# A change to a kernel

A Trainium2 kernel in raw Bass. Each change is traced through the code before it is run; then its result is given, and at the end why.

## The inputs

From the reference program:

~~~python
kernel_name = 'mk_recurrent_d2_jaxref_r8_09d4a2'
~~~

The reference program's inputs, by name, type and shape:

~~~text
L0_attn_x: float32 [1, 1024, 256]
L0_attn_wq: float32 [256, 16, 128]
L0_attn_wk: float32 [256, 16, 128]
L0_attn_wv: float32 [256, 16, 128]
L0_attn_wo: float32 [16, 128, 256]
L0_attn_q_scale: float32 [128]
L0_attn_k_scale: float32 [128]
L0_ffn_router_w: float32 [32, 256]
L0_ffn_e_bias: float32 [32]
L0_ffn_W_gate: float32 [32, 256, 128]
L0_ffn_W_up: float32 [32, 256, 128]
L0_ffn_W_down: float32 [32, 128, 256]
L0_ffn_shared_gate: float32 [256, 256]
L0_ffn_shared_up: float32 [256, 256]
L0_ffn_shared_down: float32 [256, 256]
L1_attn_Wq: float32 [256, 128]
L1_attn_Wk: float32 [256, 128]
L1_attn_Wkg1: float32 [256, 16]
L1_attn_Wkg2: float32 [16, 128]
L1_attn_bkg2: float32 [128]
L1_attn_Wv: float32 [256, 256]
L1_attn_Wg: float32 [256, 256]
L1_attn_bg: float32 [256]
L1_attn_Wo: float32 [256, 256]
L1_attn_ln1_w: float32 [256]
L1_attn_ln2_w: float32 [256]
L1_attn_W1: float32 [256, 704]
L1_attn_W3: float32 [256, 704]
L1_attn_W2: float32 [704, 256]
L1_ffn_router_w: float32 [256, 64]
L1_ffn_router_bias: float32 [64]
L1_ffn_wg: float32 [64, 256, 64]
L1_ffn_wu: float32 [64, 256, 64]
L1_ffn_wd: float32 [64, 64, 256]
L1_ffn_swg: float32 [2, 256, 256]
L1_ffn_swu: float32 [2, 256, 256]
L1_ffn_swd: float32 [2, 256, 256]
~~~

## The kernel

This version passes the check below. Parts that the changes do not touch are left out, as marked.

~~~python
import concourse.bass as bass
import numpy as np
from concourse import mybir
from contextlib import ExitStack
F32 = mybir.dt.float32
F16 = mybir.dt.float16
I32 = mybir.dt.int32
U32 = mybir.dt.uint32
ALU = mybir.AluOpType
ACT = mybir.ActivationFunctionType
AX = mybir.AxisListType
P = 128
T = 1024
NT = T // P
D = 256
DC = D // P
HALF = 512
LN_EPS = 1e-5
X_TILES = 2
H, HD = 16, 128
RMS_EPS0 = 1e-6
WSCALE = 64.0
E0, NG0, GE0, TKG0, K0, I0 = 32, 8, 4, 3, 4, 128
CAP = int(np.ceil(1.25 * T / E0))
# ... lines 25 to 31 left out
HID = 704
E1, F1, K1 = 64, 64, 4
# ... lines 34 to 36 left out
WINDOWS = OVER + E1
# ... lines 38 to 41 left out
        self.engine, self.done, self.count = engine, done, 0
# ... lines 43 to 53 left out
    env.update(ident=ident, ident16=ident16)
    done = env["sem"]("ident_done")
# ... lines 56 to 65 left out
    chain(pool.affine_select(out=out, in_=out, compare_op=ALU.is_ge, fill=0.0, base=first, pattern=pattern,
                             channel_multiplier=channel_multiplier))
    chain(pool.affine_select(out=out, in_=out, compare_op=ALU.is_ge, fill=0.0, base=width - 1 - first,
                             pattern=[[-step, n] for step, n in pattern], channel_multiplier=-channel_multiplier))
# ... lines 70 to 72 left out
    steps = sb("steps", [P, CAP], F32)
    slot_expert = sb("slot_expert", [P, ST, E0], F32)
    env.update(ones16=ones16, upper16=upper16, steps=steps, slot_expert=slot_expert)
    done = env["sem"]("masks_done")
    def fill(pool):
        chain = Chain(pool, done)
        chain(pool.memset(ones16[:, :], 1.0))
        chain(pool.affine_select(out=upper16[:, :], in_=ones16[:, :], compare_op=ALU.is_gt, fill=0.0,
                                 base=0, pattern=[[1, P]], channel_multiplier=-1))
# ... lines 82 to 88 left out
    env.update(spread=spread, gather_h=gather_h)
    done = env["sem"]("head_masks_done")
    def fill(pool):
        chain = Chain(pool, done)
# ... lines 93 to 95 left out
def layer_norm(nc, env, tag, x, xn, xnT, interleaved=False, loads=None, side=None, stats=None,
               squares=None):
    sem, ident, psum = env["sem"], env["ident"], env["psum"]
# ... lines 99 to 164 left out
    sem, psum, ident = env["sem"], env["psum"], env["ident"]
    xnT, ones16, upper16, steps = env["xnT"], env["ones16"], env["upper16"], env["steps"]
# ... lines 167 to 169 left out
        def tmp(name, shape, dt=F32):
            return local.enter_context(nc.sbuf_tensor("r0_" + name, shape, dt))
# ... lines 172 to 183 left out
        w3 = [tmp(f"w{i}", [P, 2, D]) for i in range(3)]
        sg, up = tmp("sg", [P, 2, HALF]), tmp("up", [P, 2, HALF])
        w3_loaded = [sem(f"r0_w3_{i}") for i in range(3)]
        wT_ready, wT_done, gu_ready, silu_done, up_done, h_ready = (sem("r0_" + s) for s in ("wT", "wTd", "gu", "si", "up", "h"))
        loaded = [sem("r0_ld0"), sem("r0_ld1")]
        member_ready, gathered, xg_done, ws_ready, wm_done = (sem("r0_" + s) for s in ("me", "ga", "xg", "ws", "wm"))
# ... lines 190 to 193 left out
        sel_ready, pos_ready, dve_done = (sem("r0_" + s) for s in ("sel", "pos", "dve"))
# ... lines 195 to 374 left out
def experts0(nc, env):
    sem, psum, xg_h, xg_l, yT, wf, loaded = (env[k] for k in ("sem", "psum", "xg_h", "xg_l", "yT", "wf", "expert_loaded"))
    w_h, w_l, w_ready, xnT = (env[k] for k in ("w_h", "w_l", "w_ready", "xnT"))
    with ExitStack() as local:
        def tmp(name, shape, dt=F32):
            return local.enter_context(nc.sbuf_tensor("e0_" + name, shape, dt))
        BANKS = 4
        sg, hf = ([tmp(f"{n}{b}", [P, CAP]) for b in range(BANKS)] for n in ("sg", "hf"))
        h_h, h_l = ([tmp(f"{n}{b}", [P, CAP], F16) for b in range(BANKS)] for n in ("hh", "hl"))
        wh_ready, gu_ready, silu_done, h_ready, hh_ready, hl_ready, y_ready, y_done, x_high = (
            sem("e0_" + s) for s in ("nwh", "gu", "si", "h", "hh", "hl", "y", "yd", "xh"))
# ... lines 386 to 403 left out
                def gate_up(i, b):
                    pe.wait_ge(w_ready, EB * i + b + 1)
                    slots = bass.ds((EB * i + b) * CAP, CAP)
                    for j in range(2):
                        out = psum[:, b % BANKS, j * CAP:(j + 1) * CAP]
                        for c in range(DC):
                            wh, wl = w_h[b][:, DC * j + c, :], w_l[b][:, DC * j + c, :]
                            pe.matmul(out, wh, xg_h[:, c, slots], start=(c == 0), stop=False)
                            pe.matmul(out, wh, xg_l[:, c, slots], start=False, stop=False)
                            last = pe.matmul(out, wl, xg_h[:, c, slots], start=False, stop=(c == DC - 1))
                    last.then_inc(gu_ready, 1)
# ... lines 415 to 427 left out
                def silu(i, b):
                    act.wait_ge(gu_ready, EB * i + b + 1)
                    act.activation(sg[b % BANKS][:, :], psum[:, b % BANKS, 0:CAP], ACT.Silu,
                                   scale=1.0 / WSCALE).then_inc(silu_done, 1)
# ... lines 432 to 441 left out
                def hidden(i, b):
                    dve.wait_ge(silu_done, EB * i + b + 1)
                    dve.scalar_tensor_tensor(hf[b % BANKS][:, :], psum[:, b % BANKS, CAP:2 * CAP], 1.0 / WSCALE,
                                             sg[b % BANKS][:, :], ALU.mult, ALU.mult).then_inc(h_ready, 1)
                def hidden_low(i, b):
                    dve.wait_ge(hh_ready, EB * i + b + 1)
                    dve.tensor_tensor(h_l[b % BANKS][:, :], hf[b % BANKS][:, :], h_h[b % BANKS][:, :],
                                      ALU.subtract).then_inc(hl_ready, 1)
# ... lines 450 to 466 left out
    sem, psum, ident, ident16 = (env[k] for k in ("sem", "psum", "ident", "ident16"))
# ... lines 468 to 470 left out
        def tmp(name, shape, dt=F32):
            return local.enter_context(nc.sbuf_tensor("c0_" + name, shape, dt))
        yw_h, yw_l = tmp("yw_h", [P, ST, D], F16), tmp("yw_l", [P, ST, D], F16)
        turned = [tmp(f"turned{b}", [P, ST, P], F16) for b in range(2)]
        y_ready, yh_done, yl_done, m_ready, m_done, o_ready, o_done = (
            sem("c1_" + s) for s in ("y", "yh", "yl", "m", "md", "o", "od"))
# ... lines 477 to 541 left out
        def tmp(name, shape, dt=F32):
            return local.enter_context(nc.sbuf_tensor(name, shape, dt))
# ... lines 544 to 567 left out
        sem = env["sem"]
# ... lines 569 to 581 left out
        flat, high, low = (x[b][:, :, :, :].rearrange("p c j d -> p (c j d)") for x in (self.wf, self.w_h, self.w_l))
# ... lines 583 to 596 left out
class SplitWeights:
    GU, DN = 2 * DC * F1, D
    WIDTH = 2 * GU + DN
    WO, W1, W3, W2, SHARED = 0, H * D, H * D + DC * HID, H * D + 2 * DC * HID, H * D + 2 * DC * HID + 6 * D
    REST = SHARED + 3 * DC * P * (SH1 // P)
    RESTS = REST // WIDTH
    def __init__(self, nc, env, w, tmp):
        sem = env["sem"]
        self.w = w
        self.sources = [w["L1_ffn_" + k] for k in ("wg", "wu", "wd")]
        self.gu, self.dn, self.rest = env["split_gu"], env["split_dn"], env["split_rest"]
# ... lines 608 to 611 left out
        self.high, self.scaled, self.ready = (sem("e1_" + s) for s in ("ph", "pc", "pr"))
# ... lines 613 to 617 left out
        for at, name in ((self.W1, "L1_attn_W1"), (self.W3, "L1_attn_W3")):
# ... lines 619 to 632 left out
        for at, size, source, rows in self.columns:
# ... lines 634 to 664 left out
        whole = self.wf[b][:, :]
        lift = self.lift.to_broadcast([P, self.WIDTH])
        high, low = self.halves[b][:, 0, :], self.halves[b][:, 1, :]
# ... lines 668 to 697 left out
def attention0(nc, env, w):
    sem, psum, ident = env["sem"], env["psum"], env["ident"]
    xT_h, xT_l, oT_h, oT_l = (env[k] for k in ("xT_h", "xT_l", "oT_h", "oT_l"))
    SIDE = [("qk", 0), ("qk", 1), ("qk", 2), ("qk", 3), ("v", 0), ("v", 1),
# ... lines 702 to 706 left out
    VB = 3
# ... lines 708 to 710 left out
    S_BANK, O_BANK, RING = 0, 6, (4, 5, 7)
# ... lines 712 to 749 left out
        def tmp(name, shape, dt=F32):
            return local.enter_context(nc.sbuf_tensor("a0_" + name, shape, dt))
# ... lines 752 to 1137 left out
class Router1:
    def __init__(self, nc, env, w, keep):
        sem, self.psum = env["sem"], env["psum"]
# ... lines 1141 to 1146 left out
        self.out_slot = keep("r1_oslot", [P, NT, K1], U32)
# ... lines 1148 to 1158 left out
        self.count = self.psum[:, 6, 0:E1]
    def work_buffers(self, tmp, xnT):
        self.xnT = xnT
        self.rw, self.bias = tmp("rw", [P, DC, E1]), tmp("bias", [P, E1])
        self.es, self.er = (tmp(n, [P, NT, E1 + 8]) for n in ("r1_es", "r1_er"))
        self.best, self.named = tmp("best", [P, NT, 8]), tmp("named", [P, NT, 8])
        self.shifted, self.top = tmp("shifted", [P, NT, E1]), tmp("top", [P, NT])
        self.sel16 = tmp("sel16", [P, NT, E1], F16)
        self.ones16, self.upper16 = tmp("ones16", [P, P], F16), tmp("upper16", [P, P], F16)
        self.ones, self.experts, self.row = tmp("ones", [P, E1]), tmp("experts", [OVER, E1]), tmp("row", [1, P])
        self.rank, self.reach = tmp("rank", [OVER, 1]), tmp("reach", [OVER, 1])
        self.upto = tmp("upto", [P, E1])
        self.extra, self.extra_upto, self.extra_before = (tmp(n, [P, E1]) for n in ("extra", "extra_upto", "extra_before"))
        self.mine, self.part = (tmp(n, [OVER, E1]) for n in ("mine", "part"))
        self.found = tmp("found", [OVER, 2])
# ... lines 1174 to 1185 left out
        chain = Chain(pool, self.masks_done)
        chain(pool.memset(self.ones16[:, :], 1.0))
        chain(pool.affine_select(out=self.upper16[:, :], in_=self.ones16[:, :], compare_op=ALU.is_gt, fill=0.0,
                                 base=0, pattern=[[1, P]], channel_multiplier=-1))
# ... lines 1190 to 1215 left out
        self.chain = chain = Chain(dve, self.dve_done)
# ... lines 1217 to 1228 left out
        chain, upto, start1, key = self.chain, self.upto[:, :], self.start1[:, :], self.key[:, :, :]
# ... lines 1230 to 1238 left out
    def find_windows(self, dve):
        chain, some = self.chain, slice(0, OVER)
        start1 = self.start1[some, :]
        extra, extra_upto, before, mine, part = (
# ... lines 1243 to 1250 left out
        extra_upto, before = self.extra_upto[some, :], self.extra_before[some, :]
# ... lines 1252 to 1260 left out
        dve.tensor_scalar(self.main_offset[:, :], self.start1[0:1, :], -1.0, None, ALU.add).then_inc(self.table_ready, 1)
    def place_outputs(self, dve, chain, late, part):
# ... lines 1263 to 1277 left out
    def mix(self, dve, chain, part):
        sel, prob, total = self.sel[:, :, :], self.prob[:, :, :], self.total[:, :]
        if part == 1:
            chain(dve.tensor_tensor(prob, prob, sel, ALU.mult))
        chain(dve.reduce_sum(total, prob, AX.X))
        chain(dve.reciprocal(total, total))
        chain(dve.tensor_tensor(prob, prob, bcast(total, 2, E1), ALU.mult))
    def share_out(self, dve, chain, equal, share, k):
        key, prob = self.out_key[:, :, :], self.prob[:, :, :]
        chain(dve.tensor_tensor(equal, key, bcast(self.best_out[:, :, k], 2, E1), ALU.is_equal))
        chain(dve.tensor_tensor(equal, equal, prob, ALU.mult))
# ... lines 1289 to 1294 stand in the diff
        self.source = env["split_rest"][:, :, SplitWeights.SHARED:]
        self.weights = keep("s1_w", [P, 2, self.QUARTERS, 3 * DC, P], F16)
        self.loaded = sem("s1_ld")
        (self.gu_ready, self.silu_done, self.up_done, self.h_ready, self.hh_ready, self.hl_ready, self.y_ready, self.y_done) = (
# ... lines 1299 to 1305 stand in the diff
        q, half = k // 2, k % 2
        if k == 0:
            pe.wait_ge(self.loaded, 16)
        if k >= 2:
            pe.wait_ge(self.up_done, k - 1)
        cols = slice(half * HALF, (half + 1) * HALF)
        for j in range(2):
            out = self.psum[:, 4 + 2 * half + j, :]
            for c in range(DC):
                wh, wl = (self.weights[:, part, q, DC * j + c, :] for part in range(2))
                pe.matmul(out, wh, self.xT_h[:, c, cols], start=(c == 0), stop=False)
                pe.matmul(out, wh, self.xT_l[:, c, cols], start=False, stop=False)
# ... lines 1318 to 1339 stand in the diff
            pe.wait_ge(self.y_done, n - 3)
        half, cols = n // 4, slice((n % 4) * P, (n % 4 + 1) * P)
        out = self.psum[:, 4 + n % 4, 0:D]
        for q in range(self.QUARTERS):
            hh, hl = self.h_h[2 * q + half][:, cols], self.h_l[2 * q + half][:, cols]
            wh, wl = (self.weights[:, part, q, 2 * DC:, :].rearrange("p c d -> p (c d)") for part in range(2))
            pe.matmul(out, hh, wh, start=(q == 0), stop=False)
            pe.matmul(out, hl, wh, start=False, stop=False)
            last = pe.matmul(out, hh, wl, start=False, stop=(q == self.QUARTERS - 1))
        last.then_inc(self.y_ready, 1)
    def down_done(self, act, n, out):
        act.wait_ge(self.y_ready, n + 1)
        act.activation(out[:, n, :], self.psum[:, 4 + n % 4, 0:D], ACT.Copy, scale=1.0 / WSCALE).then_inc(self.y_done, 1)
class Blocks1:
    PAIRS = WINDOWS // 2
    EXTRA = OVER // 2
    WEIGHTS, ROWS, HIDDEN = 6, 4, 3
    def __init__(self, nc, env, router, xTs, weights, results):
        self.psum, self.table, self.xTs = env["psum"], router.table, xTs
        self.gu_src, self.dn_src = env["split_gu"], env["split_dn"]
        self.y_dram = nc.dram_tensor("block_outputs", [WINDOWS * P, D], F32, kind="Internal").ap()
        sem = env["sem"]
# ... lines 1362 to 1365 left out
        (self.x_pool, self.x_dve, self.gu_ready, self.silu_ready, self.h_ready, self.hh_ready, self.hl_ready, self.y_ready,
         self.y_done) = (sem("e1_" + s) for s in ("xp", "xv", "gu", "si", "h", "hh", "hl", "y", "yd"))
        self.gu = [weights(f"e1_gu{b}", [P, 2, 2, 2, DC, F1], F16) for b in range(self.WEIGHTS)]
        self.dn = [weights(f"e1_dn{b}", [P, 2, D], F16) for b in range(self.WEIGHTS)]
        self.xw = [weights(f"e1_xw{b}", [P, 2, 2 * DC, P], F16) for b in range(self.ROWS)]
        self.sg, self.hf = ([weights(f"e1_{n}{b}", [P, P]) for b in range(self.HIDDEN)] for n in ("sg", "hf"))
        self.h_h, self.h_l = ([results(f"e1_{n}{b}", [P, P], F16) for b in range(self.HIDDEN)] for n in ("hh", "hl"))
# ... lines 1373 to 1385 left out
    def load(self, sp, q):
        pair, b = self.order[q], q % self.WEIGHTS
        gu, dn = self.gu[b], self.dn[b]
# ... lines 1389 to 1409 left out
    def gate_up(self, pe, q):
# ... lines 1411 to 1424 left out
    def down(self, pe, q):
# ... lines 1426 to 1429 left out
        for part, (hidden, high_low) in enumerate(((self.h_h, 0), (self.h_h, 1), (self.h_l, 0))):
            for e in range(2):
                rows = self.rows_of(e)
# ... lines 1433 to 1435 left out
    def silu(self, act, q):
        k = q % self.HIDDEN
        act.wait_ge(self.gu_ready, q + 1)
        if q >= self.HIDDEN:
            act.wait_ge(self.h_ready, q - self.HIDDEN + 1)
        act.activation(self.sg[k][:, :], self.gate_bank(q)[:, 0:P], ACT.Silu, scale=1.0 / WSCALE).then_inc(self.silu_ready, 1)
# ... lines 1442 to 1461 left out
    def hidden(self, dve, q):
        k = q % self.HIDDEN
        dve.wait_ge(self.silu_ready, q + 1)
        if q >= self.HIDDEN:
            dve.wait_ge(self.y_ready, q - self.HIDDEN + 1)
        dve.scalar_tensor_tensor(self.hf[k][:, :], self.gate_bank(q)[:, P:2 * P], 1.0 / WSCALE, self.sg[k][:, :],
                                 ALU.mult, ALU.mult).then_inc(self.h_ready, 1)
        dve.wait_ge(self.h_ready, q + 1)
        dve.tensor_copy(self.h_h[k][:, :], self.hf[k][:, :]).then_inc(self.hh_ready, 1)
        dve.wait_ge(self.hh_ready, q + 1)
        dve.tensor_tensor(self.h_l[k][:, :], self.hf[k][:, :], self.h_h[k][:, :], ALU.subtract).then_inc(self.hl_ready, 1)
def gated_linear_attention(nc, env, w, out):
    sem, psum, ident, ident16, x = env["sem"], env["psum"], env["ident"], env["ident16"], env["x"]
    KD = GH * GK
    G1 = 16
    FT = -(-HID // P)
    SIZE = {F32: 4, I32: 4, U32: 4, F16: 2}
    def at(kb, name, shape, dt=F32):
        return nc.alloc_sbuf_tensor_at("g_" + name, shape, dt, offset=int(kb * 1024))
    def shelf(start, end):
        place = [int(start * 1024)]
        def put(name, shape, dt=F32):
            here, size = place[0], int(np.prod(shape[1:])) * SIZE[dt]
            place[0] = here + -(-size // 32) * 32
            assert place[0] <= end * 1024, (name, place[0])
            return nc.alloc_sbuf_tensor_at("g_" + name, shape, dt, offset=here)
        return put
    keep = shelf(194, 208)
    router = Router1(nc, env, w, keep)
    share, ln = keep("share", [P, NT, K1]), keep("ln", [P, 2, DC])
# ... lines 1492 to 1509 left out
    qT, kT, dec = (at(25 + 4 * i, n, [P, T]) for i, n in enumerate(("qT", "kT", "dec")))
    v_h, v_l = at(37, "v_h", [P, 2, T], F16), at(41, "v_l", [P, 2, T], F16)
    mid, z, e = at(45, "mid", [G1, T]), at(49, "z", [P, T]), at(53, "e", [P, T])
    kv, state, qs = ([at(57 + 8 * i + 4 * b, f"{n}{b}", [P, T]) for b in range(2)] for i, n in enumerate(("kv", "state", "qs")))
    silu_g, o, oT = at(81, "silu_g", [P, NT, D]), at(89, "o", [P, NT, D]), at(97, "oT", [P, 2, T])
    shared = Shared1(nc, env, w, shelf(105, 117))
    s1, mix = at(117, "s1", [P, NT, D]), at(125, "mix", [P, NT, D])
# ... lines 1517 to 1532 stand in the diff
    def square(act, source, which, n):
        if n:
# ... lines 1535 to 1546 left out
    qk_done, dve_done, vh_done, v_free, xs_stored = (sem("g1_" + s) for s in ("qd", "dd", "vh", "vf", "xs"))
    v_spread, kv_ready, st_ready, qs_ready, o_step, oT_done, z_read, e_made, ln_made, dec_made = (
        sem("g2_" + s) for s in ("v", "kv", "st", "qs", "o", "oT", "zr", "ea", "ln", "dc"))
    xs = nc.dram_tensor("sorted_tokens", [SLOTS1, 2 * D], F16, kind="Internal").ap()
# ... lines 1551 to 1562 left out
        pool.indirect_dma_start(xs, bass.IndirectOffsetOnAxis(ap=router.slot[:, n, k:k + 1], axis=0),
                                xhl[:, n, :], None).then_inc(xs_stored, 16)
    def two(bank):
        return psum[:, bank:bank + 2, :].rearrange("p a b -> p (a b)")
    with nc.Block() as block:
# ... lines 1568 to 1587 left out
        def _(pool):
# ... lines 1589 to 1595 left out
            for n in range(NT):
                high, low = (xhl[:, n, i * D:(i + 1) * D].rearrange("p (c q) -> p c q", c=DC) for i in range(2))
                whole = xn[:, n, :].rearrange("p (q c) -> p c q", c=DC)
# ... lines 1599 to 1811 left out
        def _(dve):
            def low(n):
                cols = slice(n * P, (n + 1) * P)
                dve.wait_ge(xT_high, n + 1)
                dve.wait_ge(xnT_done, n + 1)
                dve.tensor_tensor(env["xT_l"][:, :, cols], psum[:, 4 + n % 2, 0:D].rearrange("p (c t) -> p c t", c=DC),
                                  env["xT_h"][:, :, cols], ALU.subtract).then_inc(xT_low, 1)
# ... lines 1819 to 1875 left out
            dve.scalar_tensor_tensor(z[:, :], z[:, :], 0.0, e[:, :], ALU.min, ALU.subtract).then_inc(dve_done, 1)
            values_low(0, 2)
            for s in range(STEPS):
# ... lines 1879 to 1889 left out
                dve.tensor_tensor_scan(state[s % 2][:, :], dec[:, :], kv[s % 2][:, :], 0.0, ALU.mult, ALU.add).then_inc(st_ready, 1)
# ... lines 1891 to 1901 left out
    big = ogT[:, :, :].rearrange("p c t -> p (c t)").rearrange("p (h d) -> p h d", d=GV)
    dve_done, sq_done, rt_done, og_ready, t_ready, evac, y_ready, s_done = (
        sem("g4_" + s) for s in ("d", "sq", "rt", "og", "t", "e", "y", "s"))
    ms2_done, rt2_done, inv2_done, x2r_ready, t2_ready, x2_high, x2_low, tail_done = (
        sem("g5_" + s) for s in ("ms", "rt", "iv", "xr", "t", "h", "l", "z"))
# ... lines 1907 to 1914 stand in the diff
                psum[:, 6 + i % 2, :].rearrange("p (a s) -> p a s", a=2 * DC))
    def tokens_of(n):
        return slice(n * P, (n + 1) * P)
    def wait_sorted(engine):
        engine.wait_ge(router.table_loaded, 16)
# ... lines 1920 to 1922 left out
    with nc.Block() as block:
        @block.vector
        def _(dve):
# ... lines 1926 to 1930 left out
            def add_residual(n):
                dve.wait_ge(y_ready, n + 1)
                dve.tensor_tensor(s1[:, n, :], psum[:, 4 + n % 4, 0:D], xn[:, n, :], ALU.add).then_inc(s_done, 1)
            def normed(n):
                dve.tensor_scalar(x2r[:, n, :], s1[:, n, :], inv[:, n:n + 1], None, ALU.mult).then_inc(x2r_ready, 1)
            def low(n):
                dve.wait_ge(x2_high, n + 1)
                for c in range(DC):
# ... lines 1939 to 1944 stand in the diff
                    chain(dve.reduce_sum(mean[:, :], oh, AX.X))
# ... lines 1946 to 1982 stand in the diff
            for q in range(3):
                blocks.copy_rows(dve, q, 1, blocks.x_dve)
            for q in range(PAIRS):
                blocks.hidden(dve, q)
# ... lines 1987 to 1993 stand in the diff
            for i in range(ROW_BUFFERS, ROW_BLOCKS):
                sp.wait_ge(rows_turned, i - ROW_BUFFERS + 1)
                load_rows(sp, i)
                if i % 2:
                    blocks.load(sp, (i - ROW_BUFFERS) // 2)
            for q in range((ROW_BLOCKS - ROW_BUFFERS) // 2, PAIRS):
# ... lines 2000 to 2022 stand in the diff
                act.wait_ge(t3_ready, n + 1)
                act.activation(o[:, n, :].rearrange("p (h c d) -> p c d h", c=2, d=8),
                               psum[:, 4 + n % 2, 0:D].rearrange("p (c d h) -> p c d h", c=2, d=8), ACT.Copy).then_inc(o_done, 1)
# ... lines 2026 to 2029 left out
            def gated_turned(n):
                act.wait_ge(t_ready, n + 1)
                act.activation(ogT[:, :, tokens_of(n)], psum[:, 4 + n % 4, 0:D].rearrange("p (c t) -> p c t", c=DC),
                               ACT.Copy).then_inc(evac, 1)
            def high(n):
                act.wait_ge(t2_ready, n + 1)
                for c in range(DC):
# ... lines 2037 to 2069 stand in the diff
            for q in range(2):
                blocks.silu(act, q)
            for q in range(PAIRS):
                if q + 2 < PAIRS:
                    blocks.silu(act, q + 2)
# ... lines 2075 to 2080 left out
        def _(pe):
# ... lines 2082 to 2104 left out
            def product(n):
# ... lines 2106 to 2111 left out
                last.then_inc(y_ready, 1)
            def turn_normed(n):
                pe.wait_ge(x2r_ready, n + 1)
                if n >= 4:
                    pe.wait_ge(x2_low, n - 3)
# ... lines 2117 to 2149 stand in the diff
                turn_rows(2 * n + 1)
            for q in range(2):
                blocks.gate_up(pe, q)
            for q in range(PAIRS):
                if q + 2 < PAIRS:
# ... lines 2155 to 2172 stand in the diff
            for at in range(0, NT, OUT_TILES):
                sp.wait_ge(x_ready, at + OUT_TILES)
# ... lines 2175 to 2178 left out
        def _(pool):
            blocks.wait_stored(pool)
            for i in range(NT * K1):
# ... lines 2182 to 2278 stand in the diff
    with ExitStack() as ctx:
        def sb(name, shape, dt):
            return ctx.enter_context(nc.sbuf_tensor(name, shape, dt))
        in_use = []
        def sem(name):
            in_use.append(nc.alloc_semaphore(name=name))
            return in_use[-1]
# ... lines 2286 to 2298 left out
        with ExitStack() as layer0:
            def tmp(name, shape, dt):
                return layer0.enter_context(nc.sbuf_tensor(name, shape, dt))
# ... lines 2302 to 2304 left out
            with ExitStack() as norm:
                env["xn"] = norm.enter_context(nc.sbuf_tensor("xn0", [P, NT, D], F32))
                env["xnT"] = xnT = norm.enter_context(nc.sbuf_tensor("xnT0", [P, DC, T], F32))
# ... lines 2308 to 2313 left out
            env["split_rest"] = nc.dram_tensor("split_rest", [P, 2, SplitWeights.REST], F16, kind="Internal").ap()
# ... lines 2315 to 2339 left out
~~~

## The check

Each version is built for the chip and then run in the instruction-level simulator with its race detector on. The run must end, and the outputs must be finite and agree with the reference within bounds. A version can fail by a data race, a semaphore race, a deadlock, NaN or inf, wrong values, a read of memory that it has not written, or a refusal by the build. The simulator fills memory that was never written with NaN and refuses most reads of bytes that still belong to an earlier tile.

## Change 1, to the kernel above

~~~diff
--- before.py
+++ after.py
@@ -1289,6 +1289,7 @@
         chain(dve.reduce_sum(share[:, :, k], equal, AX.X))
 class Shared1:
     QUARTERS = SH1 // P
+    RING = 4
     def __init__(self, nc, env, w, keep):
         sem = env["sem"]
         self.psum, self.xT_h, self.xT_l = env["psum"], env["xT_h"], env["xT_l"]
@@ -1299,7 +1300,7 @@
             sem("s1_" + s) for s in ("gu", "si", "up", "h", "hh", "hl", "y", "yd"))
     def work_buffers(self, hidden, tmp):
         self.h_h, self.h_l = ([hidden(f"s1_h{x}{k}", [P, HALF], F16) for k in range(2 * self.QUARTERS)] for x in "hl")
-        self.sg, self.up = ([tmp(f"s1_{n}{b}", [P, HALF]) for b in range(2)] for n in ("sg", "up"))
+        self.sg, self.up = ([tmp(f"s1_{n}{b}", [P, HALF]) for b in range(self.RING)] for n in ("sg", "up"))
     def load(self, sp):
         sp.dma_start(self.weights[:, :, :, :, :].rearrange("p a q c f -> p a (q c f)"), self.source).then_inc(self.loaded, 16)
     def gate_up(self, pe, k):
@@ -1318,22 +1319,23 @@
                 last = pe.matmul(out, wl, self.xT_h[:, c, cols], start=False, stop=(c == DC - 1))
         last.then_inc(self.gu_ready, 1)
     def silu(self, act, k):
-        half = k % 2
+        bank, b = 4 + 2 * (k % 2), k % self.RING
         act.wait_ge(self.gu_ready, k + 1)
-        if k >= 2:
-            act.wait_ge(self.hl_ready, k - 1)
-        act.activation(self.sg[half][:, :], self.psum[:, 4 + 2 * half, :], ACT.Silu, scale=1.0 / WSCALE).then_inc(self.silu_done, 1)
-        act.activation(self.up[half][:, :], self.psum[:, 5 + 2 * half, :], ACT.Copy, scale=1.0 / WSCALE).then_inc(self.up_done, 1)
+        if k >= self.RING:
+            act.wait_ge(self.hl_ready, k - self.RING + 1)
+        act.activation(self.sg[b][:, :], self.psum[:, bank, :], ACT.Silu, scale=1.0 / WSCALE).then_inc(self.silu_done, 1)
+        act.activation(self.up[b][:, :], self.psum[:, bank + 1, :], ACT.Copy, scale=1.0 / WSCALE).then_inc(self.up_done, 1)
     def hidden(self, pool, k):
+        b = k % self.RING
         pool.wait_ge(self.silu_done, k + 1)
         pool.wait_ge(self.up_done, k + 1)
-        pool.tensor_tensor(self.up[k % 2][:, :], self.sg[k % 2][:, :], self.up[k % 2][:, :], ALU.mult).then_inc(self.h_ready, 1)
+        pool.tensor_tensor(self.up[b][:, :], self.sg[b][:, :], self.up[b][:, :], ALU.mult).then_inc(self.h_ready, 1)
     def high(self, act, k):
         act.wait_ge(self.h_ready, k + 1)
-        act.activation(self.h_h[k][:, :], self.up[k % 2][:, :], ACT.Copy).then_inc(self.hh_ready, 1)
+        act.activation(self.h_h[k][:, :], self.up[k % self.RING][:, :], ACT.Copy).then_inc(self.hh_ready, 1)
     def low(self, pool, k):
         pool.wait_ge(self.hh_ready, k + 1)
-        pool.tensor_tensor(self.h_l[k][:, :], self.up[k % 2][:, :], self.h_h[k][:, :], ALU.subtract).then_inc(self.hl_ready, 1)
+        pool.tensor_tensor(self.h_l[k][:, :], self.up[k % self.RING][:, :], self.h_h[k][:, :], ALU.subtract).then_inc(self.hl_ready, 1)
     def down(self, pe, n):
         pe.wait_ge(self.hl_ready, 2 * self.QUARTERS)
         if n >= 4:
@@ -1517,16 +1519,16 @@
     xTs = at(25, "xTs", [P, 2 * DC, SLOTS1 + P], F16)
     ROW_BUFFERS = 8
     rows = [at(141 + 2 * b, f"rows{b}", [P, 2, 2 * D], F16) for b in range(ROW_BUFFERS)]
-    ogT, equal, wo = at(66, "ogT", [P, DC, T]), at(74, "equal", [P, NT, E1]), at(76, "wo", [P, DC, D])
-    shared.work_buffers(shelf(141, 157), shelf(58, 66))
+    ogT, equal, wo = at(66, "ogT", [P, DC, T]), at(78, "equal", [P, NT, E1]), at(76, "wo", [P, DC, D])
+    shared.work_buffers(shelf(141, 157), shelf(117, 133))
     x2r, x2T_h, x2T_l = at(97, "x2r", [P, NT, D]), at(81, "x2T_h", [P, DC, T], F16), at(85, "x2T_l", [P, DC, T], F16)
     blocks = Blocks1(nc, env, router, xTs, shelf(165, 194), shelf(208, 224))
     mlp = at(58, "mlp", [P, 2, SplitWeights.SHARED - SplitWeights.W1], F16)
     yg = at(25, "yg", [P, NT, K1, D])
-    late_at = shelf(141, 175)
+    late_at = shelf(141, 165)
     hT_h, hT_l = (late_at("m_" + n, [P, FT, T], F16) for n in ("hTh", "hTl"))
-    sg, hf = (late_at("m_" + n, [P, 2, HALF]) for n in ("sg", "hf"))
-    prod = [late_at(f"m_prod{b}", [P, D]) for b in range(2)]
+    sg, hf = (at(89 + 4 * i, "m_" + n, [P, 2, HALF]) for i, n in enumerate(("sg", "hf")))
+    prod = [at(165 + b, f"m_prod{b}", [P, D]) for b in range(2)]
     ln_loaded = [sem(f"g1_lnl{i}") for i in range(2)]
     wo_loaded, mlp_loaded = sem("g4_wl"), sem("m1_l")
     squares_done = [sem(f"g1_ss{i}") for i in range(2)]
@@ -1907,8 +1909,22 @@
     rows_turned, rows_act, rows_dve = (sem("g4_" + s) for s in ("rt16", "ra", "rv"))
     oh = o[:, :, :].rearrange("p n (h d) -> p (n h) d", h=GH)
     PAIRS, SHARED_HALVES = blocks.PAIRS, 2 * shared.QUARTERS
-    TURN_OUT, PRODUCT, DOWN, TURN2, AHEAD = 16, 20, 25, 36, 3
-    WO_AT, MLP_AT, counts = 8, PAIRS - 4, {}
+    TURN_OUT, PRODUCT, DOWN, TURN2, MLP, AHEAD = 8, 11, 13, 21, 25, 4
+    WO_AT, MLP_AT = 5, 19
+    mixed, gate_ready, p_ready, x_ready = (sem("m1_" + s) for s in ("mi", "ga", "p", "x"))
+    mlp_gu, mlp_silu, mlp_h, mlp_hh, mlp_hl, mlp_y, mlp_done = (sem("m1_" + s) for s in ("gu", "si", "h", "hh", "hl", "y", "yd"))
+    UP, DOWN_PART = DC * HID, 2 * DC * HID
+    PIECES = [(i * UP, (i + 1) * UP) for i in range(2)] + [(DOWN_PART, SplitWeights.SHARED - SplitWeights.W1)]
+    w1, w3 = (mlp[:, :, at0:at1].rearrange("p a (c n) -> p a c n", c=DC) for at0, at1 in PIECES[0:2])
+    w2 = mlp[:, :, DOWN_PART:].rearrange("p a (f n) -> p a f n", f=FT)
+    steps = [(f, half) for half in range(2) for f in range(FT)]
+    def step_pair(s):
+        return MLP + 3 * s // 2
+    def step_at(q, lag):
+        return [s for s in range(len(steps)) if step_pair(s) + lag == q]
+    def step_place(s):
+        f, half = steps[s]
+        return f, min(P, HID - f * P), slice(half * HALF, (half + 1) * HALF)
     def turned_rows(i):
         at = 2 * P * i
         return (xTs[:, :, at:at + 2 * P].bitcast(F32),
@@ -1939,6 +1955,18 @@
                     last = dve.scalar_tensor_tensor(x2T_l[:, c, tokens_of(n)], psum[:, 4 + n % 4, c * P:(c + 1) * P],
                                                     ln[:, 1, c:c + 1], x2T_h[:, c, tokens_of(n)], ALU.mult, ALU.subtract)
                 last.then_inc(x2_low, 1)
+            def hidden(s):
+                f, rows, cols = step_place(s)
+                dve.wait_ge(mlp_silu, s + 1)
+                if s >= 2:
+                    dve.wait_ge(mlp_hl, s - 1)
+                dve.scalar_tensor_tensor(hf[0:rows, s % 2, :], psum[0:rows, 5 + 2 * (s % 2), :], 1.0 / WSCALE,
+                                         sg[0:rows, s % 2, :], ALU.mult, ALU.mult).then_inc(mlp_h, 1)
+            def hidden_low(s):
+                f, rows, cols = step_place(s)
+                dve.wait_ge(mlp_hh, s + 1)
+                dve.tensor_tensor(hT_l[0:rows, f, cols], hf[0:rows, s % 2, :], hT_h[0:rows, f, cols],
+                                  ALU.subtract).then_inc(mlp_hl, 1)
             def side(q):
                 if q == 0:
                     dve.wait_ge(o_done, NT)
@@ -1946,37 +1974,46 @@
                     chain(dve.tensor_scalar(mean[:, :], mean[:, :], 1.0 / GV, None, ALU.mult))
                 elif q == 1:
                     chain(dve.tensor_tensor(oh, oh, bcast(mean[:, :], 2, GV), ALU.subtract))
-                elif q == 6:
+                elif q == 4:
                     dve.wait_ge(sq_done, 1)
                     chain(dve.reduce_sum(var[:, :], big[:, :, :], AX.X))
                     chain(dve.tensor_scalar(var[:, :], var[:, :], 1.0 / GV, RMS_EPS1, ALU.mult, ALU.add))
-                elif q == 9:
+                elif q == 6:
                     dve.wait_ge(rt_done, 1)
                     chain(dve.reciprocal(std[:, :], std[:, :]))
                     chain(dve.tensor_tensor(oh, oh, bcast(std[:, :], 2, GV), ALU.mult))
-                elif q == 10:
+                elif q == 7:
                     dve.tensor_tensor(o[:, :, :], o[:, :, :], silu_g[:, :, :], ALU.mult).then_inc(og_ready, 1)
-                elif 11 <= q < 15:
-                    router.place_outputs(dve, chain, equal[:, :, :], q - 11)
-                elif 15 <= q < 17:
-                    router.mix(dve, chain, q - 15)
-                elif 17 <= q < 17 + K1:
-                    router.share_out(dve, chain, equal[:, :, :], share, q - 17)
-                elif PRODUCT + AHEAD <= q < PRODUCT + AHEAD + NT // 2:
-                    for n in range(2 * (q - PRODUCT - AHEAD), 2 * (q - PRODUCT - AHEAD + 1)):
+                elif 8 <= q < 12:
+                    router.place_outputs(dve, chain, equal[:, :, :], q - 8)
+                elif 12 <= q < 14:
+                    router.mix(dve, chain, q - 12)
+                elif 14 <= q < 16:
+                    if q == 14:
+                        dve.wait_ge(shared.hl_ready, SHARED_HALVES)
+                    for n in range(4 * (q - 14), 4 * (q - 13)):
                         add_residual(n)
-                elif q == TURN2 - 6:
+                elif 16 <= q < 18:
+                    router.share_out(dve, chain, equal[:, :, :], share, q - 16)
+                elif q == 18:
                     dve.wait_ge(squares_done[1], NT)
                     dve.tensor_scalar(ms[:, :], ms[:, :], 1.0 / D, RMS_EPS1, ALU.mult, ALU.add).then_inc(ms2_done, 1)
-                elif q == TURN2 - 3:
+                elif q == 20:
                     dve.wait_ge(rt2_done, 1)
                     dve.reciprocal(inv[:, :], inv[:, :]).then_inc(inv2_done, 1)
                     dve.wait_ge(inv2_done, 1)
-                elif TURN2 - 3 < q < TURN2 + 1:
-                    for n in range(NT * (q - TURN2 + 2) // 3, NT * (q - TURN2 + 3) // 3):
+                elif 21 <= q < 23:
+                    for n in range(4 * (q - 21), 4 * (q - 20)):
                         normed(n)
-                elif TURN2 + AHEAD < q <= TURN2 + AHEAD + NT:
-                    low(q - TURN2 - AHEAD - 1)
+                elif 23 <= q < 25:
+                    router.share_out(dve, chain, equal[:, :, :], share, q - 21)
+                elif TURN2 + AHEAD <= q < TURN2 + AHEAD + NT // 2:
+                    for n in range(2 * (q - TURN2 - AHEAD), 2 * (q - TURN2 - AHEAD) + 2):
+                        low(n)
+                for s in step_at(q, 6):
+                    hidden_low(s)
+                for s in step_at(q, 4):
+                    hidden(s)
             for i in range(1, ROW_BLOCKS, 2):
                 turned(i)
             wait_sorted(dve)
@@ -1987,7 +2024,6 @@
                 if q + 3 < PAIRS:
                     blocks.copy_rows(dve, q + 3, 1, blocks.x_dve)
                 side(q)
-            counts["shares"] = chain.count
         @block.sync
         def _(sp):
             sp.wait_ge(router.table_loaded, 16)
@@ -2000,23 +2036,22 @@
                 blocks.load(sp, q)
                 if q == WO_AT:
                     sp.dma_start(wo[:, :, :], w["L1_attn_Wo"].rearrange("(c p) n -> p c n", p=P)).then_inc(wo_loaded, 16)
-                if q == MLP_AT:
-                    sp.wait_ge(y_ready, NT)
-                    sp.wait_ge(shared.hl_ready, SHARED_HALVES)
-                    sp.wait_ge(dve_done, counts["shares"])
-                    sp.dma_start(mlp[:, :, :], env["split_rest"][:, :, SplitWeights.W1:SplitWeights.SHARED]).then_inc(mlp_loaded, 16)
+                if MLP_AT <= q < MLP_AT + len(PIECES):
+                    at0, at1 = PIECES[q - MLP_AT]
+                    if q == MLP_AT:
+                        sp.wait_ge(y_ready, NT)
+                    sp.dma_start(mlp[:, :, at0:at1],
+                                 env["split_rest"][:, :, SplitWeights.W1 + at0:SplitWeights.W1 + at1]).then_inc(mlp_loaded, 16)
         @block.gpsimd
         def _(pool):
             pool.memset(xTs[:, :, SLOTS1:], 0.0).then_inc(tail_done, 1)
             wait_sorted(pool)
             for q in range(PAIRS):
                 blocks.copy_rows(pool, q, 0, blocks.x_pool)
-                k, odd = (q - 6) // 2, q % 2
-                if 0 <= k < SHARED_HALVES:
-                    if odd:
-                        shared.low(pool, k)
-                    else:
-                        shared.hidden(pool, k)
+                if 7 <= q < 7 + SHARED_HALVES:
+                    shared.low(pool, q - 7)
+                if 5 <= q < 5 + SHARED_HALVES:
+                    shared.hidden(pool, q - 5)
         @block.scalar
         def _(act):
             def out_turned(n):
@@ -2037,33 +2072,49 @@
                     last = act.activation(x2T_h[:, c, tokens_of(n)], psum[:, 4 + n % 4, c * P:(c + 1) * P], ACT.Copy,
                                           scale=ln[:, 1, c:c + 1])
                 last.then_inc(x2_high, 1)
+            def mlp_gate(s):
+                f, rows, cols = step_place(s)
+                act.wait_ge(mlp_gu, s + 1)
+                if s >= 2:
+                    act.wait_ge(mlp_h, s - 1)
+                act.activation(sg[0:rows, s % 2, :], psum[0:rows, 4 + 2 * (s % 2), :], ACT.Silu,
+                               scale=1.0 / WSCALE).then_inc(mlp_silu, 1)
+            def mlp_high(s):
+                f, rows, cols = step_place(s)
+                act.wait_ge(mlp_h, s + 1)
+                act.activation(hT_h[0:rows, f, cols], hf[0:rows, s % 2, :], ACT.Copy).then_inc(mlp_hh, 1)
             def side(q):
-                if q % 2 and q // 2 < SHARED_HALVES:
-                    shared.silu(act, q // 2)
-                if q % 2 == 0 and 0 <= q // 2 - 1 < SHARED_HALVES:
-                    shared.high(act, q // 2 - 1)
-                if q == 3:
+                if 1 <= q < 1 + SHARED_HALVES:
+                    shared.silu(act, q - 1)
+                if 3 <= q < 3 + SHARED_HALVES:
+                    shared.high(act, q - 3)
+                if q == 1:
                     act.wait_ge(dve_done, 3)
                     act.activation(big[:, :, :], oh, ACT.Square).then_inc(sq_done, 1)
-                if q == 6:
+                if q == 3:
                     act.wait_ge(dve_done, 5)
                     act.activation(std[:, :], var[:, :], ACT.Sqrt).then_inc(rt_done, 1)
-                if TURN_OUT + 1 <= q < TURN_OUT + 1 + NT // 2:
-                    for n in range(2 * (q - TURN_OUT - 1), 2 * (q - TURN_OUT)):
+                if TURN_OUT + 1 <= q < TURN_OUT + 3:
+                    for n in range(4 * (q - TURN_OUT - 1), 4 * (q - TURN_OUT)):
                         gated_turned(n)
-                if PRODUCT + 4 <= q < PRODUCT + 4 + NT // 2:
-                    for n in range(2 * (q - PRODUCT - 4), 2 * (q - PRODUCT - 3)):
+                if DOWN + 1 <= q < DOWN + 1 + NT:
+                    shared.down_done(act, q - DOWN - 1, mix)
+                if 14 <= q < 16:
+                    for n in range(4 * (q - 14), 4 * (q - 13)):
                         act.wait_ge(s_done, n + 1)
                         square(act, s1[:, n, :], 1, n)
-                if DOWN + 1 <= q < DOWN + 1 + NT:
-                    shared.down_done(act, q - DOWN - 1, mix)
-                if q == TURN2 - 6:
+                if q == 17:
                     act.wait_ge(ms2_done, 1)
                     act.activation(inv[:, :], ms[:, :], ACT.Sqrt).then_inc(rt2_done, 1)
                 if q == TURN2:
                     act.wait_ge(ln_loaded[1], 16)
-                if TURN2 + 1 <= q < TURN2 + 1 + NT:
-                    high(q - TURN2 - 1)
+                if TURN2 + 1 <= q < TURN2 + 1 + NT // 2:
+                    for n in range(2 * (q - TURN2 - 1), 2 * (q - TURN2)):
+                        high(n)
+                for s in step_at(q, 1):
+                    mlp_gate(s)
+                for s in step_at(q, 3):
+                    mlp_high(s)
             for n in range(NT):
                 out_turned(n)
                 turned(2 * n)
@@ -2117,33 +2168,53 @@
                 for c in range(DC):
                     last = pe.transpose(psum[:, 4 + n % 4, c * P:(c + 1) * P], x2r[:, n, c * P:(c + 1) * P], ident[:, :])
                 last.then_inc(t2_ready, 1)
+            def mlp_step(s):
+                f, rows, cols = step_place(s)
+                if s == 0:
+                    pe.wait_ge(mlp_loaded, 16 * len(PIECES))
+                    pe.wait_ge(x2_low, NT // 2)
+                if s == FT:
+                    pe.wait_ge(x2_low, NT)
+                if s >= 2:
+                    pe.wait_ge(mlp_h, s - 1)
+                part = slice(f * P, f * P + rows)
+                for j, w in enumerate((w1, w3)):
+                    out = psum[0:rows, 4 + 2 * (s % 2) + j, :]
+                    for c in range(DC):
+                        pe.matmul(out, w[:, 0, c, part], x2T_h[:, c, cols], start=(c == 0), stop=False)
+                        pe.matmul(out, w[:, 0, c, part], x2T_l[:, c, cols], start=False, stop=False)
+                        last = pe.matmul(out, w[:, 1, c, part], x2T_h[:, c, cols], start=False, stop=(c == DC - 1))
+                last.then_inc(mlp_gu, 1)
             def side(q):
-                if q % 2 == 0 and q // 2 < SHARED_HALVES:
+                if q < SHARED_HALVES:
                     if q == 0:
                         pe.wait_ge(o_done, NT)
-                    if q == 2:
+                    if q == 1:
                         pe.wait_ge(rows_act, ROW_BLOCKS // 2)
                         pe.wait_ge(rows_dve, ROW_BLOCKS // 2)
-                    shared.gate_up(pe, q // 2)
-                if TURN_OUT <= q < PRODUCT:
+                    shared.gate_up(pe, q)
+                if TURN_OUT <= q < TURN_OUT + 2:
                     if q == TURN_OUT:
                         pe.wait_ge(og_ready, 1)
                         pe.wait_ge(shared.up_done, SHARED_HALVES)
-                    for n in range(2 * (q - TURN_OUT), 2 * (q - TURN_OUT) + 2):
+                    for n in range(4 * (q - TURN_OUT), 4 * (q - TURN_OUT) + 4):
                         turn_gated(n)
-                if PRODUCT <= q < PRODUCT + NT // 2:
+                if PRODUCT <= q < PRODUCT + 2:
                     if q == PRODUCT:
                         pe.wait_ge(wo_loaded, 16)
-                    for n in range(2 * (q - PRODUCT), 2 * (q - PRODUCT) + 2):
+                    for n in range(4 * (q - PRODUCT), 4 * (q - PRODUCT) + 4):
                         product(n)
                 if DOWN <= q < DOWN + NT:
                     if q == DOWN:
                         pe.wait_ge(s_done, NT)
                     shared.down(pe, q - DOWN)
-                if TURN2 <= q < TURN2 + NT:
+                if TURN2 <= q < TURN2 + NT // 2:
                     if q == TURN2:
                         pe.wait_ge(shared.y_done, NT)
-                    turn_normed(q - TURN2)
+                    for n in range(2 * (q - TURN2), 2 * (q - TURN2) + 2):
+                        turn_normed(n)
+                for s in step_at(q, 0):
+                    mlp_step(s)
             for n in range(NT):
                 turn_state(n)
                 turn_rows(2 * n)
@@ -2155,18 +2226,15 @@
                     blocks.gate_up(pe, q + 2)
                 blocks.down(pe, q)
                 side(q)
-    gathered = [sem(f"e1_ga{n}") for n in range(NT)]
+    gathered, last_gathered = [sem(f"e1_ga{n}") for n in range(NT)], sem("e1_gl")
     def gather(pool, i):
         n, k = i // K1, i % K1
         pool.indirect_dma_start(yg[:, n, k, :], None, blocks.y_dram,
-                                bass.IndirectOffsetOnAxis(ap=router.out_slot[:, n, k:k + 1], axis=0)).then_inc(gathered[n], 16)
+                                bass.IndirectOffsetOnAxis(ap=router.out_slot[:, n, k:k + 1], axis=0))\
+            .then_inc(last_gathered if i == NT * K1 - 1 else gathered[n], 16)
     OUT_TILES = 2
     out_stored = [sem(f"m1_st{i}") for i in range(NT // OUT_TILES)]
-    mixed, gate_ready, p_ready, x_ready = (sem("m1_" + s) for s in ("mi", "ga", "p", "x"))
-    gu_ready, silu_done, h_ready, hh_ready, hl_ready, y_ready, y_done = (
-        sem("m1_" + s) for s in ("gu", "si", "h", "hh", "hl", "y", "yd"))
     with nc.Block() as block:
-        steps = [(f, half) for f in range(FT) for half in range(2)]
         @block.sync
         def _(sp):
             tokens = out.rearrange("(n p) d -> p n d", p=P)
@@ -2182,97 +2250,56 @@
                 gather(pool, i)
         @block.tensor
         def _(pe):
-            def weights_of(part):
-                whole, up, down = mlp[:, part, :], DC * HID, 2 * DC * HID
-                return (whole[:, 0:up].rearrange("p (c n) -> p c n", c=DC), whole[:, up:down].rearrange("p (c n) -> p c n", c=DC),
-                        whole[:, down:].rearrange("p (f n) -> p f n", f=FT))
-            (w1_h, w3_h, w2_h), (w1_l, w3_l, w2_l) = (weights_of(part) for part in range(2))
-            pe.wait_ge(mlp_loaded, 16)
-            for s, (f, half) in enumerate(steps):
-                rows = min(P, HID - f * P)
-                if s >= 2:
-                    pe.wait_ge(h_ready, s - 1)
-                hidden, cols = slice(f * P, f * P + rows), slice(half * HALF, (half + 1) * HALF)
-                for j, (wh, wl) in enumerate(((w1_h, w1_l), (w3_h, w3_l))):
-                    out = psum[0:rows, 2 * (s % 2) + j, :]
-                    for c in range(DC):
-                        pe.matmul(out, wh[:, c, hidden], x2T_h[:, c, cols], start=(c == 0), stop=False)
-                        pe.matmul(out, wh[:, c, hidden], x2T_l[:, c, cols], start=False, stop=False)
-                        last = pe.matmul(out, wl[:, c, hidden], x2T_h[:, c, cols], start=False, stop=(c == DC - 1))
-                last.then_inc(gu_ready, 1)
-            pe.wait_ge(hl_ready, len(steps) - 1)
             for n in range(NT):
-                if n == NT // 2:
-                    pe.wait_ge(hl_ready, len(steps))
                 if n >= 4:
-                    pe.wait_ge(y_done, n - 3)
+                    pe.wait_ge(mlp_done, n - 3)
                 out = psum[:, 4 + n % 4, 0:D]
                 for f in range(FT):
                     rows = min(P, HID - f * P)
-                    hh, hl = (h[0:rows, f, n * P:(n + 1) * P] for h in (hT_h, hT_l))
-                    pe.matmul(out, hh, w2_h[0:rows, f, :], start=(f == 0), stop=False)
-                    pe.matmul(out, hh, w2_l[0:rows, f, :], start=False, stop=False)
-                    last = pe.matmul(out, hl, w2_h[0:rows, f, :], start=False, stop=(f == FT - 1))
-                last.then_inc(y_ready, 1)
+                    hh, hl = (h[0:rows, f, tokens_of(n)] for h in (hT_h, hT_l))
+                    pe.matmul(out, hh, w2[0:rows, 0, f, :], start=(f == 0), stop=False)
+                    pe.matmul(out, hh, w2[0:rows, 1, f, :], start=False, stop=False)
+                    last = pe.matmul(out, hl, w2[0:rows, 0, f, :], start=False, stop=(f == FT - 1))
+                last.then_inc(mlp_y, 1)
         @block.scalar
         def _(act):
-            def silu(s, rows):
-                act.wait_ge(gu_ready, s + 1)
-                if s >= 2:
-                    act.wait_ge(h_ready, s - 1)
-                act.activation(sg[0:rows, s % 2, :], psum[0:rows, 2 * (s % 2), :], ACT.Silu,
-                               scale=1.0 / WSCALE).then_inc(silu_done, 1)
-            for s, (f, half) in enumerate(steps):
-                rows = min(P, HID - f * P)
-                silu(s, rows)
-                act.wait_ge(h_ready, s + 1)
-                act.activation(hT_h[0:rows, f, half * HALF:(half + 1) * HALF], hf[0:rows, s % 2, :],
-                               ACT.Copy).then_inc(hh_ready, 1)
             for n in range(NT):
                 act.wait_ge(mixed, K1 * (n + 1))
                 act.activation(mix[:, n, :], mix[:, n, :], ACT.Silu).then_inc(gate_ready, 1)
         @block.vector
         def _(dve):
-            TAKES = (4, 6, 8, 10, 11)
+            def add_hidden(n):
+                dve.wait_ge(mlp_y, n + 1)
+                dve.scalar_tensor_tensor(s1[:, n, :], psum[:, 4 + n % 4, 0:D], 1.0 / WSCALE, s1[:, n, :],
+                                         ALU.mult, ALU.add).then_inc(mlp_done, 1)
             def take(n):
-                dve.wait_ge(gathered[n], 16 * K1)
+                last = n == NT - 1
+                dve.wait_ge(gathered[n], 16 * (K1 - 1 if last else K1))
                 for k in range(K1):
+                    if last and k == K1 - 1:
+                        dve.wait_ge(last_gathered, 16)
                     if k:
                         dve.wait_ge(mixed, K1 * n + k)
                     dve.scalar_tensor_tensor(mix[:, n, :], yg[:, n, k, :], share[:, n, k:k + 1], mix[:, n, :],
                                              ALU.mult, ALU.add).then_inc(mixed, 1)
-            for s, (f, half) in enumerate(steps):
-                rows, cols = min(P, HID - f * P), slice(half * HALF, (half + 1) * HALF)
-                dve.wait_ge(silu_done, s + 1)
-                if s >= 2:
-                    dve.wait_ge(hl_ready, s - 1)
-                dve.scalar_tensor_tensor(hf[0:rows, s % 2, :], psum[0:rows, 2 * (s % 2) + 1, :], 1.0 / WSCALE,
-                                         sg[0:rows, s % 2, :], ALU.mult, ALU.mult).then_inc(h_ready, 1)
-                dve.wait_ge(hh_ready, s + 1)
-                dve.tensor_tensor(hT_l[0:rows, f, cols], hf[0:rows, s % 2, :], hT_h[0:rows, f, cols],
-                                  ALU.subtract).then_inc(hl_ready, 1)
-                if s in TAKES:
-                    take(TAKES.index(s))
             def product(n):
                 dve.wait_ge(gate_ready, n + 1)
-                dve.wait_ge(y_done, n + 1)
+                dve.wait_ge(mlp_done, n + 1)
                 if n >= 2:
                     dve.wait_ge(x_ready, n - 1)
                 dve.tensor_tensor(prod[n % 2][:, :], mix[:, n, :], s1[:, n, :], ALU.mult).then_inc(p_ready, 1)
             def add(n):
                 dve.wait_ge(p_ready, n + 1)
                 dve.tensor_tensor(x[:, n, :], x[:, n, :], prod[n % 2][:, :], ALU.add).then_inc(x_ready, 1)
+            for n in range(2):
+                add_hidden(n)
             for n in range(NT):
-                if n + len(TAKES) < NT:
-                    take(n + len(TAKES))
-                dve.wait_ge(y_ready, n + 1)
-                dve.scalar_tensor_tensor(s1[:, n, :], psum[:, 4 + n % 4, 0:D], 1.0 / WSCALE, s1[:, n, :],
-                                         ALU.mult, ALU.add).then_inc(y_done, 1)
-                if n >= 2:
-                    add(n - 2)
-                if n >= 1:
+                take(n)
+                if n + 2 < NT:
+                    add_hidden(n + 2)
+                if n:
                     product(n - 1)
-            add(NT - 2)
+                    add(n - 1)
             product(NT - 1)
             add(NT - 1)
 def program(nc, w, out):
~~~

### Trace

1. The diff in order.
 - Shared1: `RING = 4`; `sg`/`up` go from 2 to 4 buffers; `silu`, `hidden`, `high`, `low` index by `k % RING`; PSUM stays at banks 4 to 7.
 - Memory: `equal` moves 74 to 78; the shared scratch moves from 58-66 to 117-133; the MLP `sg`/`hf` move to 89 and 93; `prod` moves to 165-166; the `late_at` shelf ends at 165.
 - Schedule constants shrink; MLP helpers `steps`, `step_pair`, `step_at`, `step_place` and the `m1_` semaphores move before the second block.
 - DVE: `hidden`, `hidden_low`, and a re-timed `side`.
 - SP: the mlp load is split in three pieces at q=19, 20, 21, with the waits on `hl_ready` and `dve_done` dropped.
 - Pool: one shared half per q. ACT: `mlp_gate`, `mlp_high`, re-timed `side`. PE: `mlp_step`, re-timed `side`.
 - Last block: gate/up work removed; `last_gathered` added; the DVE order is changed.

2. Does the ring of four protect `sg` and `up`? `silu(4)` writes slot 0 after `act.wait_ge(self.hl_ready, k - self.RING + 1)`, that is hl_ready >= 1. That increment follows `low(0)`, which itself waits `hh_ready` 1, so `high(0)` and `hidden(0)` have finished with slot 0. For k=7 the wait is 4, covering slot 3. The reuse is ordered.

3. Can that ring deadlock? ACT at q=5 (`silu(4)`) needs Pool's `low(0)` at Pool q=7. That needs hh_ready 1, from ACT q=3, and Pool's earlier `hidden(0)` and `hidden(1)` at q=5, 6, fed by ACT q=1, 2. `high(0)` at ACT q=3 needs Pool q=5, fed by ACT q=1. PE `gate_up(2)` at q=2 waits up_done 1, also from ACT q=1. No cycle is visible in the printed lines.

4. Space of the moved scratch: 8 buffers x 512 x 4 = 16,384 bytes, exactly 117-133, which covers `s1` (117-125) and `mix` (125-133). Could `add_residual` write `s1` over a live `sg`? DVE q=14 first runs `dve.wait_ge(shared.hl_ready, SHARED_HALVES)`, so all halves are consumed. `mix` is written by `down_done` after `y_ready`, and the scheduled `shared.down` starts with `pe.wait_ge(self.hl_ready, 2 * self.QUARTERS)`. Both overlays are closed.

5. The mlp load loses two waits. `mlp` holds 2 x (2816+1536) x 2 = 17,408 bytes, 58-75. The old scratch at 58-66 and `equal` at 74-76 have left that range, so those waits guarded nothing there any more. `ogT` (66-74) is still inside; `sp.wait_ge(y_ready, NT)` closes its PE readers. The three DMAs share `mlp_loaded`, but the only wait is for the full 48, so no partial count is relied on. `wo` (76-78) is clear of `equal` (78-80).

6. MLP `sg`/`hf` at 89-97 lie on `o`. The readers of `o` are the PE's `turn_gated` at q=8, 9; `mlp_gate` waits `mlp_gu`, which PE raises from q=25. The Trainium skill's TensorE page says matmuls complete in program order, so this is ordered. `hT_h`/`hT_l` (141-165) lie partly on the shared hidden tiles, last read by `shared.down` at q=20, before `mlp_step(0)` on the same engine. What else may live at 157-165 is in left-out lines.

7. Handshakes across engines. ACT q=3 waits dve_done 5: DVE counts 2 at q=0, 3 at q=1, and 4, 5 at q=4. DVE q=4 needs `blocks.hidden(4)`, fed by ACT's silu(4) at iteration 2. PE q=12 `product(4)` reuses bank 4; the visible supply is DVE q=14, whose `hidden(14)` needs gate_up(14), issued by PE at q=12 before its side. These resolve.

8. The PSUM banks of the new MLP work. `turn_normed(n)` writes `psum[:, 4 + n % 4, ...]`, two tiles a pair from TURN2=21: q=21 n=0,1 (banks 4,5); q=22 n=2,3 (6,7); q=23 n=4,5 (banks 4,5 again); q=24 n=6,7 (6,7 again). The second round is protected by `pe.wait_ge(x2_low, n - 3)`: n=7 waits x2_low >= 4. ACT `high` reads n=4,5 at q=24; DVE `low` reads n=4,5 at q=27, from TURN2+AHEAD=25 with two a pair.

9. `step_pair(s) = 25 + 3*s//2`: 25, 26, 28, 29 and so on to 41. `mlp_step(0)` at PE q=25 writes `psum[0:rows, 4 + 2 * (s % 2) + j, :]`, banks 4 and 5, all 512 columns. Does anything hold it until tiles 4 and 5 are evacuated? Its waits are `mlp_loaded` 48 and `pe.wait_ge(x2_low, NT // 2)`, that is 4. Four was already reached before `turn_normed(7)` one pair earlier. It shows that tiles 0 to 3 are read, which suits the operand columns 0:512, but leaves tiles 4 and 5 unread in banks 4 and 5; they need x2_low 6.

10. Can another wait on PE supply the order? Between `turn_normed(7)` and `mlp_step(0)` PE runs `gate_up(27)` and `down(25)`; some of their waits are left out. DVE reaches `low(4)` only after `blocks.hidden(27)`, which waits silu_ready 28, hence the completion of `gate_up(27)`. So no wait inside `gate_up(27)` can include `low(4)`. `down(25)` consumes the hidden tile of pair 25, finished two DVE iterations earlier; the printed lines give it no link to pair 27's side work. Nothing printed orders the write of banks 4 and 5 against `low(4)` and `low(5)`.

11. Timing points the same way: after `low(3)` DVE must still do the three operations of `hidden(27)`, a row copy and then `low(4)`, while PE follows `gate_up(27)` with `down(25)` and the first MLP matmul. The Trainium skill's PSUM page says a TensorE write and a VectorE access to one bank and quadrant at once collide. `mlp_step(1)` at q=26 repeats this on banks 6 and 7 against tiles 6 and 7, again with no wait for them; the wait for x2_low 8 comes only at s=6.

12. Remaining places: `take(7)` waits 48 on `gathered[7]` and 16 on `last_gathered`, matching three and one DMAs. `hidden_low(11)` falls at q=41+6=47, inside 48 pairs if PAIRS is 48; the line giving OVER is left out. `prod` lies on block weights, used only in the last block.

13. Weighing: the memory overlays and handshakes close, but steps 9 and 10 leave PE writes to PSUM banks unordered with DVE reads of the previous transposes. Corrupted `x2T_l` would also give wrong values, but the race detector should meet the unordered pair first. The forecast is a data race on banks 4 and 5.

Verdict before the run: it fails with a data race (chance of passing: 4 in 100).

### Result

The version failed with a data race.

~~~text
PsumBankConflict: PSUM bank conflict (core 0): PE WRITE(psum) and the earlier Activation READ(psum) both use PSUM bank 4, partitions 0-31, and nothing orders them: the earlier instruction is Activation instruction #1017 and engine PE is only synchronized with Activation instructions through #1015.
Prior Instruction I-15059 : ACT Activation out=[dt.float16@g_x2T_h_10344_set+1536:[[2048, 128], [1, 128]]] in=[dt.float32@psum_set+2176:[[4096, 128], [1, 128]], 0, dt.float32@g_ln_10232_set+3:[[4, 128], [1, 1]], 0] func=ActivationFunctionType.Copy  update:S[g5_h]++1
Current Instruction I-16759 :  PE Matmult wait:S[g5_l]>=4 out=[dt.float32@psum_set+2048:[[4096, 128], [1, 512]]] in=[dt.float16@g_x2T_h_10344_set:[[2048, 128], [1, 512]], dt.float16@g_mlp_10378_set:[[8704, 128], [1, 128]]] start_tensor_calc=True stop_tensor_calc=False tile_size=(128, 128) tile_position=(0, 0) 
~~~

## Trying a fix

Step 9 found the missing order. The PE matmul waiting `g5_l` >= 4 is `mlp_step(0)`; psum offset 2176 and output offset 1536 make Activation #1017 tile 4, c=1 of `high`. Both evacuation engines must finish tiles 4 and 5; `mlp_step(1)` needs tiles 6 and 7.

~~~diff
--- before.py
+++ after.py
@@ -2173,6 +2173,6 @@
                 if s == 0:
                     pe.wait_ge(mlp_loaded, 16 * len(PIECES))
-                    pe.wait_ge(x2_low, NT // 2)
-                if s == FT:
+                    pe.wait_ge(x2_low, NT // 2 + 2)
+                if s == 1:
                     pe.wait_ge(x2_low, NT)
                 if s >= 2:
~~~

Count 6 follows `low(5)`, which waits for `high(5)`, so banks 4 and 5 are free; count 8 frees 6 and 7 and covers the second operand half. PE at q=25 waits for DVE q=27, whose `gate_up(27)` was already issued; q=26 likewise needs `gate_up(28)`. No cycle shows, though the waits inside left-out lines are unseen. The main remaining risk is a later fault in the overlays or last block. Chance of passing: 84 in 100.

The patched version passed the check.

The pass confirms that counts 6 and 8 order the first MLP writes of banks 4 to 7 and bring no deadlock, left-out waits included; the patched version was not run on a chip. It cures the fault. The PE now holds at q=25 and 26 until DVE's side work of q=27 and 28. The `s == 1` hunk was not tested alone.

## Why change 1 failed

The deciding rule comes from the message, and the Trainium skill's PSUM page supports it: accesses by two engines to one bank and the same 32-partition quadrant must be ordered, whatever the operands need. Before the change the MLP's gate and up matmuls stood in the last block and wrote banks 0 to 3, after the block that held the transposes had ended.

A run on a chip could be harmed: the matmul can overwrite unread transposes, and an overlapping access raises `PSUM_COLLISION`, with mostly wrong data for the colliding read.

The trace in hindsight. Steps 8 to 10 decided it. The pair that steps 10, 11 and 13 argue, the PE write against `low(4)`, is equally unordered, but the message reports ACT's `high(4)`, which step 8 places at q=24.

Step 6 is false in "The readers of `o` are the PE's `turn_gated`": ACT's Square and DVE's chain read `oh`, a view of `o`. Step 1's "Schedule constants shrink" is false of `AHEAD`, which grows from 3 to 4, and its 165-166 for `prod` gives the two start offsets; the second tile ends at 167. Its "move before the second block" is false of `step_pair`, `step_at` and `step_place`, which are new; `steps` does move, but with `half` now as its outer loop.

Step 11's second place, `mlp_step(1)` on banks 6 and 7, is closed in the patched version by x2_low 8 at s == 1. Steps 6, 7, 10 and 12 touched left-out lines. The failing run settles step 10's doubt about the waits inside `gate_up(27)` and `down(25)`: they do not order ACT's read.

To carry over. When work is moved to run beside other users of the same PSUM banks, check the first access to each bank against the last accesses to it on every other engine, as well as against the readiness of its operands; a semaphore count that satisfies the operands may be too low for the banks.
